# A change to a kernel

A Trainium2 kernel in raw Bass. Each change is traced through the code before it is run; then its result is given, and at the end why.

## The inputs

The reference program's inputs, by name, type and shape:

~~~text
x: float32 [8, 256, 128]
ctx_1024: float32 [8, 512, 128]
L0_attn_Wq: float32 [128, 128]
L0_attn_bq: float32 [128]
L0_attn_Wk: float32 [128, 128]
L0_attn_bk: float32 [128]
L0_attn_Wv: float32 [128, 128]
L0_attn_bv: float32 [128]
L0_attn_Wo: float32 [128, 128]
L0_attn_bo: float32 [128]
L0_xattn_Wq: float32 [128, 128]
L0_xattn_bq: float32 [128]
L0_xattn_Wk: float32 [128, 128]
L0_xattn_bk: float32 [128]
L0_xattn_Wv: float32 [128, 128]
L0_xattn_bv: float32 [128]
L0_xattn_Wo: float32 [128, 128]
L0_xattn_bo: float32 [128]
L0_ffn_router_w: float32 [8, 128]
L0_ffn_gate_w: float32 [8, 352, 128]
L0_ffn_up_w: float32 [8, 352, 128]
L0_ffn_down_w: float32 [8, 128, 352]
~~~

## The kernel

This version passes the check below. Parts that the changes do not touch are left out, as marked.

~~~python
from contextlib import ExitStack
import concourse.bass as bass
from concourse import mybir
F32 = mybir.dt.float32
F32R = mybir.dt.float32r
BF16 = mybir.dt.bfloat16
I32 = mybir.dt.int32
U32 = mybir.dt.uint32
ALU = mybir.AluOpType
ACT = mybir.ActivationFunctionType
AX = mybir.AxisListType
P = 128
LN_EPS = 1e-5
H, E = 16, 8
G, J = 4, 4
NP = 3
Q_SLOTS, K_SLOTS = 8, 5
K_FROM = (1, 2, 0)
U = H // 2
SCALE = 1.0 / float(E) ** 0.5
CEILING = 30.0
CH = 16
END = ("y2", "x2T", "lg", "ct")
# ... lines 24 to 38 stand in the diff
            + (("attended",) if 1 <= i < B else ()) + (("outputs0",) if 0 <= i < B else ()) + (("outputs1",) if 1 <= i <= B else ())
            + (("x1", "y1_statistics") if 0 <= i + 2 < B else ()) + (("x2", "y2_statistics") if 1 <= i <= B else ()))
def fill_numbers(B):
    at, count = {}, {"X": 0, "Y": 0}
    for i in range(-2, B + 1):
        for step, bank in ORDER:
            if step in parts(i, B):
                count[bank] += 1
                at[step, i] = count[bank]
    return at
def wait_apart(eng, w, sem, count):
    if isinstance(count, int):
        eng.wait_ge(sem, count)
        return
    eng.compute_val(count)
    eng.wait_ge(w["sem"], w["n"])
    eng.wait_ge(sem, count)
def routing_buffers(sb, QT, NE):
    r = {n: sb(n, [P, QT, NE]) for n in ("rank", "position", "mine")}
    r["chosen"] = sb("chosen", [P, QT, NE], BF16)
    r.update({n: sb(n, [P, QT]) for n in ("top", "first", "slot_f")})
    r["slot"] = sb("slot", [P, QT], U32)
    return r
def choose(V, link, r, route, logits):
    QT, NE = r["rank"].shape[1:]
    link(V.tensor_reduce(r["top"][:], logits, AX.X, ALU.max))
    for n in range(QT):
        last = V.scalar_tensor_tensor(r["rank"][:, n], logits[:, n], r["top"][:, n:n + 1], route["rank"], ALU.is_equal, ALU.mult)
    link(last)
    link(V.tensor_reduce(r["first"][:], r["rank"][:], AX.X, ALU.max))
    return V.tensor_tensor(r["chosen"][:], r["rank"][:], r["first"][:].unsqueeze(2).broadcast_to([P, QT, NE]), ALU.is_equal)
def count_chosen(mm, bank, r, w):
    NE = r["rank"].shape[2]
    first, second = r["chosen"][:, 0], r["chosen"][:, 1]
    earlier, ones = w["counting"][:, 0], w["counting"][:, 1]
    mm(bank[:, 0:NE], earlier, first)
    mm(bank[:, NE:2 * NE], earlier, second, True, False)
    mm(bank[:, NE:2 * NE], ones, first, False, True)
    mm(bank[:, 2 * NE:3 * NE], ones, first, True, False)
    return mm(bank[:, 2 * NE:3 * NE], ones, second, False, True)
def place_chosen(V, link, r, w, counts):
    QT, NE = r["rank"].shape[1:]
    link(V.tensor_tensor(r["position"][:], counts[:, 0:QT * NE].rearrange("p (t e) -> p t e", t=QT),
                         w["next_slot"][:].unsqueeze(1).broadcast_to([P, QT, NE]), ALU.add))
    link(V.tensor_tensor(w["next_slot"][:], w["next_slot"][:], counts[:, QT * NE:(QT + 1) * NE], ALU.add))
    link(V.tensor_tensor(r["mine"][:], r["position"][:], r["chosen"][:], ALU.mult))
    link(V.tensor_reduce(r["slot_f"][:], r["mine"][:], AX.X, ALU.add))
    return V.tensor_copy(r["slot"][:], r["slot_f"][:])
def list_buffers(sb, NE, NT):
    NS = NT + NE - 1
    r = {n: sb(n, [P, NE]) for n in ("tokens", "tiles", "ends", "before", "jump")}
    r.update({n: sb(n, [P, NS, NE]) for n in ("past", "jumps")})
    r.update({n: sb(n, [P, NS]) for n in ("expert_f", "jumped", "tile_f")})
    r["over"] = sb("over", [P, NE, NT])
    r["ahead"] = sb("ahead", [P, NE + 1])
    r["expert"] = sb("expert", [P, NS], I32)
    r["tile_at"] = sb("tile_at", [P, NS], I32)
    r["next_slot"] = sb("next_slot_int", [1, NE], I32)
    return r
def list_tiles(V, link, w):
# ... lines 99 to 101 left out
    link(V.tensor_tensor(r["tokens"][:], w["next_slot"][:], c["region"], ALU.subtract))
    V.memset(r["ahead"][:, NE:NE + 1], float(NE * (NT + 1)))
    link(V.tensor_tensor(r["over"][:], r["tokens"][:].unsqueeze(2).broadcast_to([P, NE, NT]),
                         c["steps"].unsqueeze(1).broadcast_to([P, NE, NT]), ALU.is_gt))
    link(V.tensor_reduce(r["tiles"][:], r["over"][:], AX.X, ALU.add))
    link(V.tensor_tensor_scan(r["ends"][:], c["ones8"], r["tiles"][:], 0.0, ALU.mult, ALU.add))
    link(V.tensor_tensor(r["past"][:], r["ends"][:].unsqueeze(1).broadcast_to([P, NS, NE]),
                         c["tile"].unsqueeze(2).broadcast_to([P, NS, NE]), ALU.is_le))
    link(V.tensor_reduce(r["expert_f"][:], r["past"][:], AX.X, ALU.add))
    V.tensor_scalar(r["expert"][:], r["expert_f"][:], float(NE - 1), None, ALU.min).then_inc(w["list_ready"], 1)
    link(V.tensor_tensor(r["before"][:], r["tiles"][:], r["ends"][:], ALU.subtract))
    link(V.tensor_tensor(r["ahead"][:, 0:NE], r["before"][:], c["region_tile"], ALU.add))
    link(V.tensor_tensor(r["jump"][:], r["ahead"][:, 1:NE + 1], r["ahead"][:, 0:NE], ALU.subtract))
    link(V.tensor_tensor(r["jumps"][:], r["past"][:], r["jump"][:].unsqueeze(1).broadcast_to([P, NS, NE]), ALU.mult))
    link(V.tensor_reduce(r["jumped"][:], r["jumps"][:], AX.X, ALU.add))
    link(V.scalar_tensor_tensor(r["tile_f"][:], r["jumped"][:], r["ahead"][:, 0:1], c["tile"], ALU.add, ALU.add))
# ... lines 118 to 126 left out
def attention(nc, ctx, w, io):
    B, S, D = io["x"].shape
    SC = io["ctxT"].shape[1] // B
    QT, KT = S // P, SC // P
    x_t = io["x"].rearrange("b (t p) d -> b p t d", p=P)
    at = fill_numbers(B)
    def number(step, i, back=0):
        return at[step, i - back]
    def x1T_of(b):
        return w["x1T"][:, bass.ds(b, 1)].rearrange("p b s -> p (b s)")
    def sb(name, shape, dt=F32):
        return ctx.enter_context(nc.sbuf_tensor(name, shape, dt))
    def sem(name):
        return w["whole"].enter_context(nc.semaphore(name))
# ... lines 141 to 144 left out
    v1 = sb("v1", [P, QT, D])
# ... lines 146 to 150 left out
    p1T = sb("p1T", [P, QT, S])
# ... lines 152 to 158 left out
    x1 = sb("x1", [P, QT, D])
    ctxb = sb("ctxb", [P, SC])
    qsplit = sb("qsplit", [P, NP, S], BF16)
    ksplit = sb("ksplit", [P, NP, SC], BF16)
    qrest = sb("qrest", [P, S])
    krest = sb("krest", [P, SC])
    sq = sb("sq", [P, S], BF16)
    sk = sb("sk", [P, SC], BF16)
# ... lines 167 to 176 left out
    aT = sb("aT", [P, S])
# ... lines 178 to 180 left out
    ve2 = sb("ve2", [P, QT])
    rstd2 = sb("rstd2", [P, QT])
    x2s = sb("x2s", [P, QT, D + 4])
    x2T = sb("x2T", [P, S])
    half = sb("half", [P, QT])
    warm = sb("warm_exp", [P, 1])
    NE = w["next_slot"].shape[1]
    r = routing_buffers(sb, QT, NE)
    qd = nc.dram_tensor("q_parts", [Q_SLOTS, P, S], BF16).ap()
    kd = nc.dram_tensor("k_parts", [K_SLOTS, P, SC], BF16).ap()
    step_of_numbers = sb("step_of_numbers", [P, QT, 4], I32)
    od = nc.dram_tensor("outputs_and_sums", [P, G, S], F32).ap()
    psS = ctx.enter_context(nc.psum_tensor("psS", [P, 2, J * S], F32))
    psO = ctx.enter_context(nc.psum_tensor("psO", [P, G, S], F32))
    psX = ctx.enter_context(nc.psum_tensor("psX", [P, 512], F32))
    psY = ctx.enter_context(nc.psum_tensor("psY", [P, 512], F32))
    ps = {"X": psX, "Y": psY}
    filled = {"X": sem("X_filled"), "Y": sem("Y_filled")}
    taken = {"X": sem("X_taken"), "Y": sem("Y_taken")}
    xT_in, xrow_in, ctx_in = sem("xT_in"), sem("xrow_in"), sem("ctx_in")
    xb_ready, rstd1_ready, x1b_ready, rstd2_ready = (
        sem(n) for n in ("xb_ready", "rstd1_ready", "x1b_ready", "rstd2_ready"))
    tokens_ready, routed, chosen_ready, slots_ready = (
        sem(n) for n in ("tokens_ready", "routed", "chosen_ready", "slots_ready"))
    next_ready, listed, filled_up = sem("next_slots_ready"), sem("listed"), sem("filled_up")
    half_set, rden_rows_ready = sem("half_set"), sem("rden_rows_ready")
    negmax_ready, shift_ready, rsum_ready = sem("negmax_ready"), sem("shift_ready"), sem("rsum_ready")
    t1_ready, st1_ready, mv1_ready, ve1_ready, x1_ready = (
        sem(n) for n in ("t1_ready", "st1_ready", "mv1_ready", "ve1_ready", "x1_ready"))
    t2_ready, st2_ready, mv2_ready, ve2_ready, x2_ready = (
        sem(n) for n in ("t2_ready", "st2_ready", "mv2_ready", "ve2_ready", "x2_ready"))
    qhigh_ready, khigh_ready, rden_ready = sem("qhigh_ready"), sem("khigh_ready"), sem("rden_ready")
    qmid_ready, kmid_ready, qlow_ready, klow_ready = (sem(n) for n in ("qmid_ready", "kmid_ready", "qlow_ready", "klow_ready"))
    w["banks_taken"] = [(taken[bank], max(n for (step, _), n in at.items() if BANK[step] == bank)) for bank in ("X", "Y")]
    o_out, att_in, aT_ready = sem("outputs_out"), sem("outputs_in"), sem("aT_ready")
    bv_ready, wvo_done, wvo_ready = sem("bv_cols_ready"), sem("wvo_done"), sem("wvo_ready")
    norms_ready, worst_ready, worst_all_ready = sem("norm_products_ready"), sem("worst_ready"), sem("worst_of_all_ready")
    prod = sb("norm_products", [P, B])
    worst = sb("worst", [P, 1])
    worst_all = sb("worst_all", [1, 1])
    sq_ready, sk_ready = sem("sq_ready"), sem("sk_ready")
    heads_ready, vaug_cleared = sem("heads_ready"), sem("vaug_cleared")
    kd_in, qd_in, kst_in, qst_in, qst_cleared = (sem(n) for n in ("kd_in", "qd_in", "kst_in", "qst_in", "qst_cleared"))
    QD_IN, KD_IN, QST_IN, KST_IN = 3 * 16, 2 * 16, 2 * 16, 3 * 16
    scores_done, probs_ready, pv_done, o_taken = (sem(n) for n in ("scores_done", "probs_ready", "pv_done", "o_taken"))
    block = w["block"]
    def rounds(eng, one):
        for i in range(-2, B + 1):
            one(i, i % 2, parts(i, B))
    @block.sync
    def _(sp):
        for dst, src in w["first_loads"]:
            sp.dma_start(dst, src).then_inc(w["first_in"], 16)
        load_x = lambda b: sp.dma_start(xTb[:], io["xT"][:, bass.ds(b * S, S)]).then_inc(xT_in, 16)
        load_rows = lambda b: sp.dma_start(xrow[:], x_t[bass.ds(b, 1)].rearrange("b p t d -> p (b t) d")).then_inc(xrow_in, 16)
        load_ctx = lambda b: sp.dma_start(ctxb[:], io["ctxT"][:, bass.ds(b * SC, SC)]).then_inc(ctx_in, 16)
# ... lines 237 to 246 stand in the diff
            if "attended" in steps:
                sp.wait_ge(o_taken, 2 * i)
                if i > 1:
                    sp.wait_ge(att_in, 32 * (i - 1))
                sp.dma_start(od, oS[:]).then_inc(o_out, 16)
            if i == 0:
                sp.wait_ge(w["empty_ready"], 2)
                for dst, src in w["background"]:
                    sp.dma_start(dst, src).then_inc(w["background_in"], 16)
            if "attended" in steps:
                sp.wait_ge(o_out, 16 * i)
                if i > 1:
                    sp.wait_ge(aT_ready, i - 1)
# ... lines 260 to 268 stand in the diff
                    sp.wait_ge(kst_in, KST_IN * (i + 1))
                sp.wait_ge(klow_ready, i + 2)
                for first in range(0, K_SLOTS, NP):
                    n = min(NP, K_SLOTS - first)
                    sp.dma_start(kd[first:first + n].rearrange("n p s -> p n s"), ksplit[:, 0:n]).then_inc(kd_in, 16)
                if i >= 0:
                    sp.wait_ge(qst_in, QST_IN * (i + 1))
                sp.wait_ge(qlow_ready, i + 2)
                for first in range(0, Q_SLOTS, NP):
                    n = min(NP, Q_SLOTS - first)
                    sp.dma_start(qd[first:first + n].rearrange("n p s -> p n s"), qsplit[:, 0:n]).then_inc(qd_in, 16)
                sp.wait_ge(kd_in, KD_IN * (i + 2))
                if i >= 1:
                    sp.wait_ge(scores_done, CH * i)
                k_rows = kd.rearrange("n (r u) s -> (n r) (u s)", u=U)
                for n, first in enumerate(K_FROM):
# ... lines 285 to 299 stand in the diff
        def mm_whole(out_, l, r, start=True, stop=True, **k):
            return nc.tensor.matmul(out_, l, r, start=start, stop=stop, **k)
        def mm_columns(out_, l, r, start=True, stop=True):
            for n in range(P // 32):
                last = mm_whole(out_[32 * n:32 * n + 32], l[:, 32 * n:32 * n + 32], r, start, stop,
                          tile_position=(0, 32 * n), skip_group_check=True)
            return last
        def turn_columns(out_, l, ident):
            return mm_columns(out_, l, ident)
        def step(name, i, p):
            beside_scores = 0 <= i < B
            mm = mm_columns if beside_scores else mm_whole
            turn = turn_columns if beside_scores else nc.tensor.transpose
            bank = ps[BANK[name]]
            fill = number(name, i)
            if fill > 1:
                pe.wait_ge(taken[BANK[name]], fill - 1)
            if name == "qk1":
                pe.wait_ge(xT_in, 16 * (i + 3))
                mm(bank[:, 0:S], w["wq1"], xTb[:])
                last = mm(bank[:, S:2 * S], w["wk1"], xTb[:])
            elif name == "v1":
                if i == -2:
                    pe.wait_ge(wvo_ready, 1)
                for n in range(QT):
                    last = mm(bank[:, n * D:(n + 1) * D], xTb[:, n * P:(n + 1) * P], wvo[:, 0])
            elif name == "s1":
                if i == -2:
                    pe.wait_ge(w["sem"], w["n"])
                    mm(psO[:, 0, 0:D], w["wv1T"], w["wo1"])
                    pe.wait_ge(bv_ready, 1)
                    mm(psO[:, 0, D:2 * D], bv_cols[:], w["wo1"]).then_inc(wvo_done, 1)
                pe.wait_ge(taken[BANK["qk1"]], number("qk1", i))
                for n in range(QT):
                    last = mm(bank[:, n * S:(n + 1) * S], qkT1[:, 0, n * P:(n + 1) * P], qkT1[:, 1, :])
            elif name == "p1T":
                for kt in range(QT):
                    for n in range(QT):
                        last = turn(bank[:, kt * S + n * P:kt * S + (n + 1) * P],
                                                   p1[:, n, kt * P:(kt + 1) * P], w["ident"])
            elif name == "y1":
                pe.wait_ge(taken[BANK["v1"]], number("v1", i))
                for n in range(QT):
                    for kt in range(QT):
                        last = mm(bank[:, n * D:(n + 1) * D], p1T[:, kt, n * P:(n + 1) * P], v1[:, kt, :], start=kt == 0, stop=kt == QT - 1)
            elif name == "x1T":
                pe.wait_ge(x1_ready, i + 3)
                for n in range(QT):
                    last = turn(bank[:, n * P:(n + 1) * P], x1[:, n, :], w["ident"])
            elif name == "q2":
                pe.wait_ge(taken[BANK["x1T"]], number("x1T", i, 1))
                last = mm(bank[:, 0:S], w["wq2"][:], x1T_of(i + 1))
            elif name == "k2":
                pe.wait_ge(ctx_in, 16 * (i + 2))
                last = mm(bank[:], w["wk2"][:], ctxb[:])
            elif name == "v2":
                for n in range(KT):
                    last = mm(bank[:, n * D:(n + 1) * D], ctxb[:, n * P:(n + 1) * P], w["wv2"][:])
            elif name == "nq":
                if i == -1:
                    pe.wait_ge(heads_ready, 1)
                pe.wait_ge(sq_ready, i + 2)
                last = mm(bank[:, 0:S], w["heads"][:], sq[:])
            elif name == "nk":
                pe.wait_ge(sk_ready, i + 2)
                last = mm(bank[:], w["heads"][:], sk[:])
            elif name == "y2":
                pe.wait_ge(aT_ready, i)
                for n in range(QT):
                    last = mm(bank[:, n * D:(n + 1) * D], aT[:, n * P:(n + 1) * P], w["wo2"][:])
            elif name == "x2T":
# ... lines 371 to 373 left out
            elif name == "ct":
                pe.wait_ge(chosen_ready, i)
                last = count_chosen(mm, bank, r, w)
            elif name in ("T0", "T1"):
                n = int(name == "T1")
# ... lines 379 to 381 left out
            elif name == "aT":
                pe.wait_ge(taken[BANK["T1"]], number("T1", i))
                for n in range(QT):
                    last = nc.tensor.transpose(bank[:, n * P:(n + 1) * P], att_rows[:, n].rearrange("p e h -> p (e h)"), w["ident"])
            elif name == "worst":
                pe.wait_ge(worst_ready, 1)
                last = nc.tensor.transpose(bank[0:1, 0:P], worst[:], w["ident"])
            else:
                pe.wait_ge(taken[BANK["x2T"]], number("x2T", i))
                for n in range(QT):
                    last = mm(bank[:, NE * n:NE * (n + 1)], x2T[:, n * P:(n + 1) * P], w["router"][:])
            last.then_inc(filled[BANK[name]], 1)
# ... lines 394 to 415 left out
        def one(i, p, steps):
            cross = 0 <= i < B
            for c in range(CH):
                if cross and c + 1 < CH:
                    scores(i, p, c + 1)
                if cross and c == CH - 1 and "k2" in steps:
                    scores(i + 1, 1 - p, 0)
                for name, _ in SLOTS.get(c, ()):
                    if name in steps:
# ... lines 425 to 433 left out
    def _(act):
        def one(i, p, steps):
            cross = 0 <= i < B
            for c in range(CH):
# ... lines 438 to 443 left out
                if c == EXP_BEFORE["qk1"] and "qk1" in steps:
                    bank = ps[BANK["qk1"]]
                    act.wait_ge(filled[BANK["qk1"]], number("qk1", i))
                    nc.scalar.activation(qkT1[:, 0, :], bank[:, 0:S], ACT.Identity, bias=w["bcol"][:, 0:1])
                    nc.scalar.activation(qkT1[:, 1, :], bank[:, S:2 * S], ACT.Identity,
                                         bias=w["bcol"][:, 1:2]).then_inc(taken[BANK["qk1"]], 1)
# ... lines 450 to 452 left out
                if c == EXP_BEFORE["s1"] and "s1" in steps:
                    act.wait_ge(shift_ready, i + 3)
                    for n in range(QT):
                        last = nc.scalar.activation(p1[:, n, :], ps[BANK["s1"]][:, n * S:(n + 1) * S], ACT.Exp, scale=SCALE,
                                                    bias=shift1[:, n:n + 1], accum_out=sum1[:, n:n + 1])
                    last.then_inc(taken[BANK["s1"]], 1)
# ... lines 459 to 468 left out
    def _(dve):
        V = nc.vector
        def read(name, i):
            dve.wait_ge(filled[BANK[name]], number(name, i))
            return ps[BANK[name]]
        def took(name, ins):
            ins.then_inc(taken[BANK[name]], 1)
        def split(name, i, dst, rest, n, bias, high_ready):
            bank = read(name, i)
            V.tensor_scalar(dst[:, 0, :], bank[:, 0:n], bias, None, ALU.add).then_inc(high_ready, 1)
            dve.wait_ge(high_ready, i + 2)
            took(name, V.scalar_tensor_tensor(rest[:], bank[:, 0:n], bias, dst[:, 0, :], ALU.add, ALU.subtract))
        def statistics(src, src_ready, st, st_ready, mv, mv_ready, ve, ve_ready, count):
# ... lines 482 to 490 left out
            V.tensor_scalar(ve[:], mv[:, :, 1], LN_EPS, None, ALU.add).then_inc(ve_ready, 1)
# ... lines 492 to 494 left out
        def step(name, i, p):
            if name == "k2":
                if i >= 0:
                    dve.wait_ge(kd_in, KD_IN * (i + 1))
                    dve.wait_ge(sk_ready, i + 1)
                split("k2", i, ksplit, krest, SC, w["bcol"][:, 3:4], khigh_ready)
            elif name == "q2":
                if i >= 0:
                    dve.wait_ge(qd_in, QD_IN * (i + 1))
                    dve.wait_ge(sq_ready, i + 1)
                split("q2", i, qsplit, qrest, S, w["bcol"][:, 2:3], qhigh_ready)
            elif name == "v2":
# ... lines 507 to 509 left out
                took(name, V.tensor_tensor(vaug[:, 1 - p, :, :, 0:E], bank[:].rearrange("p (t h e) -> p t h e", t=KT, h=H),
                                           w["bv2"][:].rearrange("p (h e) -> p h e", h=H).unsqueeze(1).broadcast_to([P, KT, H, E]),
                                           ALU.add))
            elif name == "v1":
                took(name, V.tensor_tensor(v1[:], read(name, i)[:, 0:QT * D].rearrange("p (t d) -> p t d", t=QT),
                                           wvo[:, 1:2].broadcast_to([P, QT, D]), ALU.add))
            elif name == "y2":
                bank = read(name, i)
                dve.wait_ge(x1b_ready, i)
                V.tensor_tensor(t2[:], bank[:, 0:QT * D].rearrange("p (t d) -> p t d", t=QT), x1b_of(i - 1), ALU.add).then_inc(t2_ready, 1)
                dve.wait_ge(t2_ready, i)
                dve.sem_inc(taken[BANK[name]], 1)
            elif name == "y2_statistics":
                statistics(t2, t2_ready, st2, st2_ready, mv2, mv2_ready, ve2, ve2_ready, i)
            elif name == "s1":
                bank = read(name, i)
                V.tensor_reduce(negmax1[:], bank[:].rearrange("p (t k) -> p t k", t=QT), AX.X, ALU.max,
                                negate=True).then_inc(negmax_ready, 1)
                dve.wait_ge(negmax_ready, i + 3)
                V.tensor_scalar(shift1[:], negmax1[:], SCALE, None, ALU.mult).then_inc(shift_ready, 1)
            elif name == "nq":
                took(name, V.tensor_reduce(w["qnorm"][:, bass.ds(i + 1, 1)], read(name, i)[:, 0:S], AX.X, ALU.max))
            elif name == "nk":
                took(name, V.tensor_reduce(w["knorm"][:, bass.ds(i + 1, 1)], read(name, i)[:], AX.X, ALU.max))
            elif name == "p1T":
                bank = read(name, i)
                V.reciprocal(rsum1[:], sum1[:]).then_inc(rsum_ready, 1)
                took(name, V.tensor_copy(p1T[:].rearrange("p t d -> p (t d)"), bank[:]))
            elif name == "x2T":
                took(name, V.tensor_copy(x2T[:], read(name, i)[:, 0:S]))
            elif name == "y1":
                bank = read(name, i)
                dve.wait_ge(xb_ready, i + 3)
                dve.wait_ge(rsum_ready, i + 3)
                for n in range(QT):
                    last = V.scalar_tensor_tensor(t1[:, n, :], bank[:, n * D:(n + 1) * D], rsum1[:, n:n + 1], xb[:, n, :],
                                                  ALU.mult, ALU.add)
                last.then_inc(t1_ready, 1)
                dve.wait_ge(t1_ready, i + 3)
                dve.sem_inc(taken[BANK[name]], 1)
            elif name == "y1_statistics":
                statistics(t1, t1_ready, st1, st1_ready, mv1, mv1_ready, ve1, ve1_ready, i + 3)
            elif name in ("T0", "T1"):
                n = int(name == "T1")
# ... lines 554 to 556 left out
                took(name, V.tensor_tensor(att_rows[:, n].rearrange("p e h -> p h e"), T[:, :, 0:E],
                                           rden_rows[:, n, :].unsqueeze(2).broadcast_to([P, H, E]), ALU.mult))
            elif name == "aT":
                V.tensor_copy(aT[:], read(name, i)[:, 0:S]).then_inc(aT_ready, 1)
                dve.wait_ge(aT_ready, i)
                dve.sem_inc(taken[BANK[name]], 1)
            elif name == "worst":
                bank = read(name, i)
                V.tensor_reduce(worst_all[:], bank[0:1, 0:P], AX.X, ALU.max).then_inc(worst_all_ready, 1)
                dve.wait_ge(worst_all_ready, 1)
                dve.sem_inc(taken[BANK[name]], 1)
                V.tensor_scalar(w["unbounded"][:], worst_all[:], 0.98 * (CEILING / SCALE) ** 2, 0.0,
                                ALU.is_le, ALU.is_equal).then_inc(w["decided"], 1)
            elif name in ("lg", "ct"):
                links = [0 if name == "lg" else 3]
# ... lines 572 to 576 left out
                if name == "lg":
                    choose(V, link, r, w["route_consts"], bank[:, 0:NE * QT].rearrange("p (t e) -> p t e", t=QT)).then_inc(chosen_ready, 1)
                    dve.sem_inc(taken[BANK[name]], 1)
                else:
                    if i > 1:
                        dve.wait_ge(w["scattered"], 32 * (i - 1))
                    place_chosen(V, link, r, w, bank).then_inc(slots_ready, 1)
                    dve.sem_inc(taken[BANK[name]], 1)
                    if i == B - 1:
                        V.tensor_copy(w["list"]["next_slot"][:], w["next_slot"][0:1]).then_inc(next_ready, 1)
                    assert links[0] == ROUTE_LINKS
            elif name == "attended":
                dve.wait_ge(att_in, 32 * i)
                V.reciprocal(rden[:], oT[:, 1]).then_inc(rden_ready, 1)
                dve.wait_ge(rden_ready, i)
                V.tensor_tensor(aT[:], oT[:, 0], rden[:], ALU.mult).then_inc(aT_ready, 1)
            elif name == "x1":
                dve.wait_ge(rstd1_ready, i + 3)
                if i > -2:
                    dve.wait_ge(x1b_ready, i + 2)
                for n in range(QT):
                    last = V.tensor_scalar(x1[:, n, :], t1[:, n, :], mv1[:, n, 0:1], rstd1[:, n:n + 1], ALU.subtract, ALU.mult)
                last.then_inc(x1_ready, 1)
            elif name == "x2":
                dve.wait_ge(rstd2_ready, i)
                if i >= 2:
                    dve.wait_ge(w["scattered"], 32 * (i - 1))
                for n in range(QT):
                    last = V.tensor_scalar(x2s[:, n, 0:D], t2[:, n, :], mv2[:, n, 0:1], rstd2[:, n:n + 1], ALU.subtract, ALU.mult)
                last.then_inc(x2_ready, 1)
            elif name == "outputs0":
                if i >= 1:
                    dve.wait_ge(o_out, 16 * i)
                outputs(0, CH * i + 8)
            elif name == "outputs1":
                outputs(1, CH * i)
                if i == B:
                    V.tensor_tensor(prod[:], w["qnorm"][:], w["knorm"][:], ALU.mult).then_inc(norms_ready, 1)
                    dve.wait_ge(norms_ready, 1)
                    V.tensor_reduce(worst[:], prod[:], AX.X, ALU.max).then_inc(worst_ready, 1)
            elif name == "x1T":
                took(name, V.tensor_copy(x1T_of(i + 2), read(name, i)[:, 0:S]))
        def x1b_of(b):
            return w["x1b"][:, bass.ds(b, 1)].rearrange("p b t d -> p (b t) d")
        def one(i, p, steps):
            for name in DVE_ORDER:
                if name in steps:
                    step(name, i, p)
        dve.wait_ge(w["sem"], w["n"])
        dve.wait_ge(w["first_in"], 16 * len(w["first_loads"]))
        V.tensor_scalar(bv_cols[:], w["route_consts"]["ones"], w["bcol"][:, 4:5], None, ALU.mult).then_inc(bv_ready, 1)
        V.tensor_copy(w["heads"][:], w["same_head"]).then_inc(heads_ready, 1)
        V.tensor_copy(w["counting"][:, 0], w["route_consts"]["earlier"])
        V.tensor_copy(w["counting"][:, 1], w["route_consts"]["ones"])
        V.tensor_copy(w["next_slot"][:], w["route_consts"]["region"])
        rounds(dve, one)
        steps = [0]
        def link(ins):
            steps[0] += 1
            ins.then_inc(listed, 1)
            dve.wait_ge(listed, steps[0])
        list_tiles(V, link, w)
    @block.gpsimd
# ... lines 640 to 678 stand in the diff
            pool.wait_ge(x2_ready, i)
            for n in range(QT):
                Q.indirect_dma_start(out=w["slots"], out_offset=bass.IndirectOffsetOnAxis(ap=r["slot"][:, n:n + 1], axis=0),
                                     in_=x2s[:, n, :], in_offset=None).then_inc(w["scattered"], 16)
        def x1b_of(b):
            return w["x1b"][:, bass.ds(b, 1)].rearrange("p b t d -> p (b t) d")
        Q.memset(half[:], -0.5).then_inc(half_set, 1)
        Q.memset(qst[:].rearrange("p b u h s -> p (b u h s)").bitcast(F32), 0.0).then_inc(qst_cleared, 1)
        Q.memset(vaug[:, :, :, :, 2 * E:32], 0.0).then_inc(vaug_cleared, 1)
        Q.memset(vaug[:, :, :, :, E:2 * E], 1.0).then_inc(vaug_cleared, 1)
        Q.memset(w["empty"][:, 0:D], 0.0).then_inc(w["empty_ready"], 1)
        Q.iota(w["empty"][:, D:D + 4].bitcast(I32), [[0, 4]], base=B * S, channel_multiplier=1).then_inc(w["empty_ready"], 1)
        numbers = x2s[:, :, D:D + 4].bitcast(I32)
        Q.iota(numbers, [[P, QT], [0, 4]], base=0, channel_multiplier=1).then_inc(tokens_ready, 1)
        Q.iota(step_of_numbers[:], [[0, QT], [0, 4]], base=S, channel_multiplier=0)
        pool.wait_ge(w["sem"], w["n"])
        rounds(pool, one)
        pool.wait_ge(filled_up, 16 * NE)
        scatter(B)
def exact_attention(nc, ctx, w, io):
    B, S, D = io["x"].shape
    SC = io["ctxT"].shape[1] // B
    QT, KT = S // P, SC // P
    CHUNKS, MAXIMA = G * KT, H * QT
    def sb(name, shape, dt=F32):
        return ctx.enter_context(nc.sbuf_tensor(name, shape, dt))
    def sem(name):
        return w["whole"].enter_context(nc.semaphore("e_" + name))
    ctxb = sb("e_ctxb", [P, SC])
    qsplit = sb("e_qsplit", [P, 2, S], F32R)
    ksplit = sb("e_ksplit", [P, 2, SC], F32R)
    kst = sb("e_kst", [P, G, SC], F32R)
    qst = sb("e_qst", [P, G, J, S], F32R)
    vaug = sb("e_vaug", [P, KT, H, 32])
    m2 = sb("e_maxima", [P, QT, J, G])
    msplit = sb("e_msplit", [H, 2, S], F32R)
    p2 = sb("e_p2", [P, 2, J * S])
    oS = sb("e_oS", [P, G, S])
    rden = sb("e_rden", [P, QT, H])
    att = sb("e_att", [P, QT, E, H])
    aT = sb("e_aT", [P, S])
    t2 = sb("e_t2", [P, QT, D])
    st2 = sb("e_st2", [P, QT, 6])
    mv2 = sb("e_mv2", [P, QT, 2])
    ve2 = sb("e_ve2", [P, QT])
    rstd2 = sb("e_rstd2", [P, QT])
    x2s = sb("e_x2s", [P, QT, D + 4])
    numbers = x2s[:, :, D:D + 4].bitcast(I32)
    step_of_numbers = sb("e_step_of_numbers", [P, QT, 4], I32)
    NE = w["next_slot"].shape[1]
    r = routing_buffers(lambda name, shape, dt=F32: sb("e_" + name, shape, dt), QT, NE)
    x2T = sb("e_x2T", [P, S])
    half = sb("e_half", [P, QT])
    qd = nc.dram_tensor("e_q_parts", [2, P, S], F32).ap()
    kd = nc.dram_tensor("e_k_parts", [2, P, SC], F32).ap()
    md = nc.dram_tensor("e_m_parts", [H, 2, S], F32).ap()
# ... lines 735 to 739 left out
    names = ("q2", "k2", "v2", "mT", "T0", "T1", "aT", "y2", "x2T", "lg", "ct")
# ... lines 741 to 748 left out
    tokens_ready, chosen_ready, slots_ready = sem("tokens_ready"), sem("chosen_ready"), sem("slots_ready")
# ... lines 750 to 753 left out
    def for_batches(eng, one, prepare=lambda: None, finish=lambda: None):
        eng.wait_ge(w["decided"], 1)
        flag = eng.value_load(w["unbounded"][0:1, 0:1], min_val=0, max_val=1)
        with eng.If(flag > 0):
# ... lines 758 to 760 left out
            with eng.Fori(0, B) as b:
                eng.wait_ge(start, b + CLEARED)
                one(b)
            eng.wait_ge(start, B + CLEARED)
# ... lines 765 to 771 left out
    def _(sp):
        def one(b):
            sp.dma_start(ctxb[:], io["ctxT"][:, bass.ds(b * SC, SC)]).then_inc(ctx_in, 16)
            sp.wait_ge(took["k2"], b + 1)
            sp.dma_start(kd.rearrange("c p s -> p c s"), ksplit[:].bitcast(F32)).then_inc(kd_in, 16)
            sp.wait_ge(took["q2"], b + 1)
            sp.dma_start(qd.rearrange("c p s -> p c s"), qsplit[:].bitcast(F32)).then_inc(qd_in, 16)
# ... lines 779 to 799 left out
        for_batches(sp, one, finish=finish)
    @block.tensor
    def _(pe):
        def mm(out_, l, r, start_=True, stop=True, **k):
            return nc.tensor.matmul(out_, l, r, start=start_, stop=stop, **k)
        def one(b):
            x1T_b = w["x1T"][:, bass.ds(b, 1)].rearrange("p b s -> p (b s)")
            pe.wait_ge(ctx_in, 16 * (b + 1))
            mm(psY[:], w["wk2"][:], ctxb[:]).then_inc(done["k2"], 1)
            mm(psX[:, 0:S], w["wq2"][:], x1T_b).then_inc(done["q2"], 1)
            pe.wait_ge(took["q2"], b + 1)
            for t in range(KT):
                last = mm(psX[:, t * D:(t + 1) * D], ctxb[:, t * P:(t + 1) * P], w["wv2"][:])
            last.then_inc(done["v2"], 1)
            pe.wait_ge(took["k2"], b + 1)
            pe.wait_ge(took["v2"], b + 1)
# ... lines 816 to 840 left out
            for n, (name, bank) in enumerate((("T0", psX), ("T1", psY))):
# ... lines 842 to 844 left out
            pe.wait_ge(took["T1"], b + 1)
            for n in range(QT):
                last = nc.tensor.transpose(psX[:, n * P:(n + 1) * P], att[:, n].rearrange("p e h -> p (e h)"), w["ident"])
            last.then_inc(done["aT"], 1)
            pe.wait_ge(took["aT"], b + 1)
            for n in range(QT):
                last = mm(psY[:, n * D:(n + 1) * D], aT[:, n * P:(n + 1) * P], w["wo2"][:])
            last.then_inc(done["y2"], 1)
# ... lines 853 to 855 left out
            last.then_inc(done["x2T"], 1)
            pe.wait_ge(took["x2T"], b + 1)
            for n in range(QT):
                last = mm(psY[:, NE * n:NE * (n + 1)], x2T[:, n * P:(n + 1) * P], w["router"][:])
            last.then_inc(done["lg"], 1)
            pe.wait_ge(chosen_ready, b + 1)
            count_chosen(mm, psX, r, w).then_inc(done["ct"], 1)
# ... lines 863 to 873 left out
    def _(dve):
# ... lines 875 to 880 left out
        def one(b):
# ... lines 882 to 889 left out
            def split(name, dst, bank, n, bias):
                read(name, bank)
                link(V.tensor_scalar(dst[:, 0, :], bank[:, 0:n], bias, None, ALU.add))
                V.scalar_tensor_tensor(dst[:, 1, :], bank[:, 0:n], bias, dst[:, 0, :].bitcast(F32),
                                       ALU.add, ALU.subtract).then_inc(took[name], 1)
            split("k2", ksplit, psY, SC, w["bcol"][:, 3:4])
            split("q2", qsplit, psX, S, w["bcol"][:, 2:3])
            V.tensor_tensor(vaug[:, :, :, 0:E], read("v2", psX)[:].rearrange("p (t h e) -> p t h e", t=KT, h=H),
                            w["bv2"][:].rearrange("p (h e) -> p h e", h=H).unsqueeze(1).broadcast_to([P, KT, H, E]),
                            ALU.add).then_inc(took["v2"], 1)
            for n in range(MAXIMA):
                g, j, t = n // (J * QT), n // QT % J, n % QT
                dve.wait_ge(max_done, MAXIMA * b + n + 1)
                V.tensor_reduce(m2[:, t, j, g:g + 1], (psY, psX)[n % 2][:], AX.X, ALU.max).then_inc(max_taken, 1)
            read("mT", psY)
            link(V.tensor_scalar(msplit[:, 0, :], psY[0:H, 0:S], -1.0, None, ALU.mult))
            V.scalar_tensor_tensor(msplit[:, 1, :], psY[0:H, 0:S], -1.0, msplit[:, 0, :].bitcast(F32),
                                   ALU.mult, ALU.subtract).then_inc(took["mT"], 1)
            dve.wait_ge(pv_done, CHUNKS * (b + 1))
            V.tensor_copy(oS[:], psO[:]).then_inc(o_taken, 1)
            for n, (name, bank) in enumerate((("T0", psX), ("T1", psY))):
                T = read(name, bank)[:].rearrange("p (h c) -> p h c", c=32)
                link(V.reciprocal(rden[:, n, :], T[:, :, E]))
                V.tensor_tensor(att[:, n].rearrange("p e h -> p h e"), T[:, :, 0:E], rden[:, n, :].unsqueeze(2).broadcast_to([P, H, E]),
                                ALU.mult).then_inc(took[name], 1)
            V.tensor_copy(aT[:], read("aT", psX)[:, 0:S]).then_inc(took["aT"], 1)
            link(V.tensor_tensor(t2[:], read("y2", psY)[:, 0:QT * D].rearrange("p (t d) -> p t d", t=QT),
                                 w["x1b"][:, bass.ds(b, 1)].rearrange("p b t d -> p (b t) d"), ALU.add))
# ... lines 918 to 923 left out
            V.tensor_scalar(ve2[:], mv2[:, :, 1], LN_EPS, None, ALU.add).then_inc(ve2_ready, 1)
            dve.wait_ge(rstd2_ready, b + 1)
            for n in range(QT):
                last = V.tensor_scalar(x2s[:, n, 0:D], t2[:, n, :], mv2[:, n, 0:1], rstd2[:, n:n + 1], ALU.subtract, ALU.mult)
            last.then_inc(x2_ready, 1)
            V.tensor_copy(x2T[:], read("x2T", psX)[:, 0:S]).then_inc(took["x2T"], 1)
            choose(V, link, r, w["route_consts"],
                   read("lg", psY)[:, 0:NE * QT].rearrange("p (t e) -> p t e", t=QT)).then_inc(chosen_ready, 1)
            place_chosen(V, link, r, w, read("ct", psX)).then_inc(slots_ready, 1)
            assert links[0] == LINKS
            dve.wait_ge(w["scattered"], 32 * (b + 1 + B))
            dve.sem_inc(start, 1)
        def finish():
            V.tensor_copy(w["list"]["next_slot"][:], w["next_slot"][0:1]).then_inc(next_ready, 1)
            steps = [0]
            def link(ins):
                steps[0] += 1
                ins.then_inc(listed, 1)
                dve.wait_ge(listed, steps[0])
# ... lines 943 to 945 left out
    def _(pool):
        Q = nc.gpsimd
        def prepare():
            pool.wait_ge(w["scattered"], 32 * B)
            Q.memset(vaug[:, :, :, E:32], 0.0).then_inc(vaug_cleared, 1)
            pool.wait_ge(vaug_cleared, 1)
            Q.memset(vaug[:, :, :, E:E + 1], 1.0).then_inc(start, 1)
            Q.memset(half[:], -0.5).then_inc(start, 1)
            Q.iota(numbers, [[P, QT], [0, 4]], base=-S, channel_multiplier=1).then_inc(start, 1)
            Q.iota(step_of_numbers[:], [[0, QT], [0, 4]], base=S, channel_multiplier=0).then_inc(start, 1)
        def one(b):
            Q.tensor_tensor(numbers, numbers, step_of_numbers[:], ALU.add).then_inc(tokens_ready, 1)
            pool.wait_ge(ve2_ready, b + 1)
            Q.tensor_tensor(rstd2[:], ve2[:], half[:], ALU.pow).then_inc(rstd2_ready, 1)
            wait_apart(pool, w, slots_ready, b + 1)
            pool.wait_ge(tokens_ready, b + 1)
            for n in range(QT):
                Q.indirect_dma_start(out=w["slots"], out_offset=bass.IndirectOffsetOnAxis(ap=r["slot"][:, n:n + 1], axis=0),
                                     in_=x2s[:, n, :], in_offset=None).then_inc(w["scattered"], 16)
        for_batches(pool, one, prepare)
def experts_buffers(nc, ctx, w, NS, D, F):
    FC = w["down"].shape[2]
    def sb(name, shape, dt=F32):
        return ctx.enter_context(nc.sbuf_tensor(name, shape, dt))
# ... lines 970 to 973 left out
def experts(nc, ctx, w, io):
    out = io["out"].rearrange("b s d -> (b s) d")
    NTOK, D = out.shape
# ... lines 977 to 980 left out
    def sem(name):
        return w["whole"].enter_context(nc.semaphore("x_" + name))
# ... lines 983 to 1001 left out
    def _(dve):
        V = nc.vector
        V.memset(hid[:], 0.0).then_inc(hid_cleared, 1)
        def hidden(s):
# ... lines 1006 to 1008 left out
            V.tensor_tensor(hid[:, s % 2, 0:F], silu[:, s % 2, :], psU[:, s % 2, 0:F], ALU.mult).then_inc(hid_ready, 1)
        def normed(s):
            dve.wait_ge(rstd3_ready, s + 1)
            V.tensor_scalar(y3[:, s], t3[:, s % 3], mv3[:, s % 3, 0:1], rstd3[:, s % 3:s % 3 + 1],
                            ALU.subtract, ALU.mult).then_inc(y3_ready, 1)
        def summed(s):
# ... lines 1015 to 1017 left out
            V.tensor_tensor(t3[:, q], psY[:, s % 2, 0:D], xs[:, s, 0:D], ALU.add).then_inc(t3_ready, 1)
# ... lines 1019 to 1023 left out
            V.tensor_scalar(ve3[:, q:q + 1], mv3[:, q, 1:2], LN_EPS, None, ALU.add).then_inc(ve3_ready, 1)
# ... lines 1025 to 1107 left out
    def _(sp):
        sp.wait_ge(w["background_in"], 16 * len(w["background"]))
        sp.wait_ge(w["list_ready"], 2)
        sp.wait_ge(w["scattered"], 32 * NT // 2)
# ... lines 1112 to 1117 left out
    def _(pool):
        Q = nc.gpsimd
        Q.memset(half3[:], -0.5).then_inc(half_set, 1)
        pool.wait_ge(half_set, 1)
        for s in range(NS + 1):
            if s < NS:
                q = s % 3
                pool.wait_ge(ve3_ready, s + 1)
                Q.tensor_tensor(rstd3[:, q:q + 1], ve3[:, q:q + 1], half3[:], ALU.pow).then_inc(rstd3_ready, 1)
            if s >= 1:
                pool.wait_ge(y3_ready, s)
                pool.wait_ge(tile_in[(s - 1) % RING], 16 * ((s - 1) // RING + 1))
                Q.indirect_dma_start(out=out, out_offset=bass.IndirectOffsetOnAxis(ap=xs[:, s - 1, D:D + 1].bitcast(U32), axis=0),
# ... lines 1131 to 1133 left out
def decoder_layer(nc, x, xT, ctxT, first_weights, weights, bias_rows, gate_up, down, out):
    B, S, D = x.shape
    NT = B * S // P
# ... lines 1137 to 1139 left out
    with ExitStack() as whole:
        def sb(name, shape, dt=F32):
            return whole.enter_context(nc.sbuf_tensor(name, shape, dt))
# ... lines 1143 to 1154 left out
        columns(weights_sb, [(w, n, D) for n in ("wv1T", "wo1", "wq2", "wk2", "wv2", "wo2")]
                + [(w, "router", NE), (w, "same_head", P), (route, "earlier", P), (route, "ones", P),
                   (route, "region", NE), (route, "region_tile", NE), (route, "rank", NE), (route, "ones8", NE), (route, "steps", NT), (route, "tile", NS)])
        columns(rows_sb, [(w, "bo1", D), (w, "bv2", D), (w, "bo2", D)])
        w["route_consts"] = route
        w["qnorm"], w["knorm"] = sb("qnorm", [P, B]), sb("knorm", [P, B])
        w["x1b"] = sb("x1b", [P, B, S // P, D])
        w["x1T"] = sb("x1T", [P, B, S])
# ... lines 1163 to 1165 left out
        w["scattered"] = whole.enter_context(nc.semaphore("rows_scattered"))
# ... lines 1167 to 1182 left out
        w["sem"] = whole.enter_context(nc.semaphore("weights_in"))
# ... lines 1184 to 1195 left out
def _laid_out(x, ctx_1024, **inputs):
    import numpy as np
    plain = np.ascontiguousarray
    B, S, D = x.shape
    NE, F, _ = inputs["L0_ffn_gate_w"].shape
    NT = B * S // P
    out = {"x": plain(x), "xT": plain(x.reshape(B * S, D).T), "ctxT": plain(ctx_1024.reshape(-1, D).T)}
# ... lines 1203 to 1243 left out
~~~

## The check

Each version is built for the chip and then run in the instruction-level simulator with its race detector on. The run must end, and the outputs must be finite and agree with the reference within bounds. A version can fail by a data race, a semaphore race, a deadlock, NaN or inf, wrong values, a read of memory that it has not written, or a refusal by the build. The simulator fills memory that was never written with NaN and refuses most reads of bytes that still belong to an earlier tile.

## Change 1, to the kernel above

~~~diff
--- before.py
+++ after.py
@@ -24,15 +24,15 @@
 PROJ = ("q2", "k2", "v2", "nq", "nk")
 SELF = ("qk1", "v1", "s1", "p1T", "y1", "x1T")
 TURN = ("T0", "T1", "aT")
-SLOTS = {0: (("q2", "Y"), ("k2", "X")), 1: (("qk1", "Y"), ("T0", "X"), ("T1", "Y")), 2: (("aT", "X"), ("worst", "Y")),
-         3: (("s1", "Y"), ("v2", "X")), 5: (("v1", "Y"), ("p1T", "X")), 7: (("y2", "Y"),), 8: (("y1", "X"),), 10: (("x2T", "X"),),
-         11: (("nq", "Y"),), 12: (("lg", "X"),), 13: (("nk", "Y"),), 14: (("ct", "X"),), 15: (("x1T", "Y"),)}
+SLOTS = {0: (("k2", "X"),), 1: (("T0", "X"), ("T1", "Y")), 2: (("aT", "X"), ("worst", "Y"), ("qk1", "Y")), 3: (("q2", "X"),),
+         4: (("s1", "Y"), ("v2", "X")), 6: (("p1T", "Y"), ("v1", "X")), 8: (("y2", "X"),), 9: (("y1", "Y"),), 11: (("nk", "Y"), ("x2T", "X")),
+         13: (("lg", "X"), ("nq", "Y")), 15: (("ct", "X"), ("x1T", "Y"))}
 ORDER = tuple(s for n in range(CH) for s in SLOTS.get(n, ()))
 BANK = dict(ORDER)
 SLOT = {step: n for n, steps in SLOTS.items() for step, _ in steps}
-EXP_BEFORE = {"qk1": 2, "s1": 4}
-DVE_ORDER = ("outputs1", "T0", "T1", "aT", "worst", "q2", "k2", "s1", "v2", "attended", "v1", "p1T", "y2", "y2_statistics", "y1", "x2", "outputs0",
-             "x2T", "y1_statistics", "nq", "lg", "x1", "nk", "ct", "x1T")
+EXP_BEFORE = {"qk1": 3, "s1": 5}
+DVE_ORDER = ("outputs1", "T0", "T1", "aT", "worst", "k2", "q2", "s1", "v2", "attended", "v1", "p1T", "outputs0", "y2", "y2_statistics", "y1", "x2",
+             "y1_statistics", "nk", "x2T", "x1", "lg", "nq", "ct", "x1T")
 def parts(i, B):
     return ((END if 1 <= i <= B else ()) + (PROJ if 0 <= i + 1 < B else ()) + (SELF if 0 <= i + 2 < B else ())
             + (TURN if i == B else ()) + (("worst",) if i == B else ())
@@ -237,10 +237,15 @@
         load_x(0)
         load_rows(0)
         load_ctx(0)
+        def load_next_x(i):
+            if i + 3 < B:
+                sp.wait_ge(filled[BANK["v1"]], number("v1", i))
+                load_x(i + 3)
+        def load_next_rows(i):
+            if i + 3 < B:
+                sp.wait_ge(xb_ready, i + 3)
+                load_rows(i + 3)
         def one(i, p, steps):
-            if "qk1" in steps and i > -2:
-                sp.wait_ge(xb_ready, i + 2)
-                load_rows(i + 2)
             if i == B:
                 sp.wait_ge(next_ready, 1)
                 fill_up(sp, w, range(NE // 2), QT + 1, filled_up)
@@ -260,9 +265,9 @@
                 for n in range(2):
                     rows = od.rearrange("(j r) g s -> r g j s", j=J)[E * n:E * n + E]
                     sp.dma_start(oT[:, n], rows.rearrange("e g j s -> (e g) j s")).then_inc(att_in, 16)
-            if "qk1" in steps and i > -2:
-                sp.wait_ge(filled[BANK["v1"]], number("v1", i, 1))
-                load_x(i + 2)
+            if i == -2:
+                load_next_x(i)
+                load_next_rows(i)
             if "k2" in steps:
                 q = 1 - p
                 if i >= 0:
@@ -285,15 +290,17 @@
                     at, size = 3 * 16 * n, 16 * min(NP, Q_SLOTS - 3 * n)
                     sp.dma_start(kst[at:at + size, q].rearrange("p u s -> p (u s)"),
                                  k_rows[16 * first:16 * first + size]).then_inc(kst_in, 16)
+                load_next_x(i)
+                if i + 2 < B:
+                    sp.wait_ge(filled[BANK["v2"]], number("v2", i))
+                    load_ctx(i + 2)
+                load_next_rows(i)
                 sp.wait_ge(qd_in, QD_IN * (i + 2))
                 if i == -1:
                     sp.wait_ge(qst_cleared, 1)
                 for half in range(2):
                     sp.dma_start(qst[half:P:2, q, :, half, :],
                                  qd.rearrange("n (e h u) s -> h (n e) (u s)", h=2, u=U)[half]).then_inc(qst_in, 16)
-                if i + 2 < B:
-                    sp.wait_ge(filled[BANK["v2"]], number("v2", i))
-                    load_ctx(i + 2)
         rounds(sp, one)
     @block.tensor
     def _(pe):
@@ -640,39 +647,42 @@
     def _(pool):
         Q = nc.gpsimd
         def one(i, p, steps):
+            if "k2" in steps:
+                pool.wait_ge(taken[BANK["k2"]], number("k2", i))
+                Q.tensor_copy(ksplit[:, 1, :], krest[:]).then_inc(kmid_ready, 1)
+                pool.wait_ge(kmid_ready, i + 2)
+                Q.tensor_tensor(ksplit[:, 2, :], krest[:], ksplit[:, 1, :], ALU.subtract).then_inc(klow_ready, 1)
+            if i > 1 and "y2" in steps:
+                scatter(i - 1)
             if "qk1" in steps:
                 pool.wait_ge(xrow_in, 16 * (i + 3))
                 if i > -2:
                     pool.wait_ge(t1_ready, i + 2)
                 Q.tensor_tensor(xb[:], xrow[:], w["bo1"][:].unsqueeze(1).broadcast_to([P, QT, D]), ALU.add).then_inc(xb_ready, 1)
             if "k2" in steps:
+                if i >= 0:
+                    pool.wait_ge(filled[BANK["nk"]], number("nk", i, 1))
+                Q.tensor_tensor(sk[:], ksplit[:, 0, :], ksplit[:, 0, :], ALU.mult).then_inc(sk_ready, 1)
                 pool.wait_ge(taken[BANK["q2"]], number("q2", i))
                 Q.tensor_copy(qsplit[:, 1, :], qrest[:]).then_inc(qmid_ready, 1)
-            if i > 1 and "y2" in steps:
-                scatter(i - 1)
-            if "k2" in steps:
-                pool.wait_ge(taken[BANK["k2"]], number("k2", i))
-                Q.tensor_copy(ksplit[:, 1, :], krest[:]).then_inc(kmid_ready, 1)
                 pool.wait_ge(qmid_ready, i + 2)
                 Q.tensor_tensor(qsplit[:, 2, :], qrest[:], qsplit[:, 1, :], ALU.subtract).then_inc(qlow_ready, 1)
-                pool.wait_ge(kmid_ready, i + 2)
-                Q.tensor_tensor(ksplit[:, 2, :], krest[:], ksplit[:, 1, :], ALU.subtract).then_inc(klow_ready, 1)
-                if i >= 0:
-                    for name in ("nq", "nk"):
-                        pool.wait_ge(filled[BANK[name]], number(name, i, 1))
-                Q.tensor_tensor(sq[:], qsplit[:, 0, :], qsplit[:, 0, :], ALU.mult).then_inc(sq_ready, 1)
-                Q.tensor_tensor(sk[:], ksplit[:, 0, :], ksplit[:, 0, :], ALU.mult).then_inc(sk_ready, 1)
-            if i > 1 and "y2" in steps:
-                pool.wait_ge(w["scattered"], 32 * (i - 1))
-                Q.tensor_tensor(numbers, numbers, step_of_numbers[:], ALU.add).then_inc(tokens_ready, 1)
             if "y2" in steps:
                 pool.wait_ge(ve2_ready, i)
                 Q.tensor_tensor(rstd2[:], ve2[:], half[:], ALU.pow).then_inc(rstd2_ready, 1)
             if "qk1" in steps:
                 pool.wait_ge(ve1_ready, i + 3)
                 Q.tensor_tensor(rstd1[:], ve1[:], half[:], ALU.pow).then_inc(rstd1_ready, 1)
+            if "k2" in steps:
+                if i >= 0:
+                    pool.wait_ge(filled[BANK["nq"]], number("nq", i, 1))
+                Q.tensor_tensor(sq[:], qsplit[:, 0, :], qsplit[:, 0, :], ALU.mult).then_inc(sq_ready, 1)
+            if "qk1" in steps:
                 pool.wait_ge(x1_ready, i + 3)
                 Q.tensor_tensor(x1b_of(i + 2), x1[:], w["bo2"][:].unsqueeze(1).broadcast_to([P, QT, D]), ALU.add).then_inc(x1b_ready, 1)
+            if i > 1 and "y2" in steps:
+                pool.wait_ge(w["scattered"], 32 * (i - 1))
+                Q.tensor_tensor(numbers, numbers, step_of_numbers[:], ALU.add).then_inc(tokens_ready, 1)
         def scatter(i):
             pool.wait_ge(slots_ready, i)
             pool.wait_ge(tokens_ready, i)
~~~

### Trace

1. Hunks in order.
 - Tables: `SLOTS` re-times and re-banks steps. q2, v1, y2 move to X; p1T, y1 move to Y; k2, v2, x2T, lg, ct stay X. `EXP_BEFORE` becomes 3 and 5. `DVE_ORDER` swaps k2/q2, moves outputs0 before y2, y1_statistics and nk ahead of x2T, and x1 before lg.
 - SP top: `load_next_x`, `load_next_rows` fetch batch i+3 (`xTb`, `xrow`, `xT_in`, `xrow_in`); the old row load goes.
 - SP middle: the old x load goes; the i == -2 case appears.
 - SP k2 block: next x, ctx and rows loads come before the `qst` loads.
 - Pool: k split first, then scatter, xb, sk, q split, rstd2, rstd1, sq, x1b, numbers. The nq and nk waits are separated.

2. Does each bank's DVE order match PE's?
 - PE on X: k2, T0, aT, q2, v2, v1, y2, x2T, lg, ct. DVE on X: T0, aT, k2, q2, v2, v1, y2, x2T, lg, ct. T0 and aT exist only at i = B, where PROJ is absent, so the mismatch never occurs.
 - PE on Y: T1, worst, qk1, s1, p1T, y1, nk, nq, x1T. DVE and ACT take them in that sequence; qk1 and s1 are taken by ACT.
 - Numbers come from `fill_numbers` over the same ORDER, and `pe.wait_ge(taken[BANK[name]], fill - 1)` follows them. `banks_taken` is computed from the same table.

3. p1T has no explicit wait for `p1`. Its Y predecessor is now s1, so fill - 1 is s1's number, incremented by ACT's last Exp. That orders both `p1` and the bank. y1's predecessor on Y is p1T, so the `p1T` buffer is copied before y1 reads it; `v1` is covered by `pe.wait_ge(taken[BANK["v1"]], number("v1", i))`. s1 waits explicitly on qk1.

4. Does DVE, taking v1 before p1T while PE issues p1T before v1, form a cycle? PE p1T needs ACT s1, which needs `shift_ready` from DVE s1, earlier in DVE_ORDER. PE v1 needs v2 taken, also earlier. DVE attended needs `att_in` 32*i, which SP issues before its k2 block of round i. No cycle. At i = -2, v1 also needs `wvo_ready`; its producer is not printed, but `wvo_done` is raised inside s1, before p1T and v1.

5. PE against ACT in a scored round. PE issues scores(3), then qk1 in slot 2; ACT reads qk1 after exp 3. Slot 3 issues scores(4), then q2, needing k2 taken and x1T(i-1). Slot 4 issues scores(5), whose buffer was freed by exp 3. Then s1; ACT waits for the shift after exp 5, and DVE reaches s1 after k2 and q2, both already issued by PE. Slot 6 issues scores(7), needing exp 5, which ACT issues before its s1 work. The body of `scores` is left out; with the two halves of `psS` this order holds.

6. outputs0 now stands before y2: can DVE wait there for PV chunks that PE cannot reach?
 - It waits for 16*i + 8 PV chunks. PE's y2 at slot 8 needs v1 taken and `aT_ready` i, both earlier in DVE_ORDER. y1 at slot 9 needs p1T and v1 taken, also earlier.
 - The first PE waits on work after outputs0 are nk (y1 taken) and x2T (y2 taken) in slot 11.
 - Where PV is issued is not printed, but chunk 7 would have to be delayed past slot 11 to block. `o_out` 16*i is implied by `att_in` 32*i, already waited for in attended.

7. SP input loads.
 - i = -2: v1(-2) filled, load x 1; `xb_ready` 1, load rows 1. i = -1: x 2 after v1(-1), rows 2 after `xb_ready` 2. Middle i = 0: x 3, rows 3. Last: i = B-4 loads B-1; at i = B-3 the guard stops.
 - qk1 at i waits `xT_in` 16*(i+3), batch i+2: at i = -1 that is 32, met by the load from round -2. Pool's `xrow_in` has the same arithmetic.
 - Overwriting: v1 is the last reader of `xTb`; qk1's matmuls were completed before s1 by the qk1 take. The row load waits for the xb that consumed the old rows. One load is in flight on each of `xT_in` and `xrow_in`, so a later load cannot fill an earlier load's count, the case that the Trainium skill's DMA page warns of.

8. Can delaying `qst` behind v1(i), v2(i) and xb(i) deadlock? PE needs the new `qst` for scores(i+1, 0) in slot 15, after v1 in slot 6. Pool xb(i) needs `t1_ready` i+2 from round i-1, rows loaded in round i-1, and scatter(i-1), whose slots come from ct in round i-1. DVE k2(i) needs `kd_in` 32*(i+1) and q2(i) needs `qd_in` 48*(i+1), both from SP's round i-1. Nothing reaches forward. `load_ctx(i + 2)` still waits for v2(i), after k2(i) on PE; k2(i+1) needs `ctx_in` 16*(i+3), which matches.

9. Pool against DVE.
 - DVE x2 waits for rstd2, and Pool makes it before waiting for `ve1_ready`, which DVE raises after x2. Good.
 - nk needs `sk_ready`, made before rstd2. DVE x1 needs rstd1, made before sq. nq needs sq, whose own wait is for nq(i-1). Pool x1b waits for x1, after which DVE does lg and nq; PE nq needs sq, already done.
 - The numbers update is last. DVE x2 and ct wait on `scattered` 32*(i-1), issued early by Pool in round i, so nothing waits for the update until scatter(i). Tokens: 1 initially, i after round i, B at the final `scatter(B)`.

10. Reuse of split buffers. `ksplit` and `krest`: DVE k2 waits `kd_in` and `sk_ready` i+1; kd went out after klow. `qsplit`: `qd_in` and `sq_ready` i+1. `sk` is read only by nk and waits for nk(i-1); `sq` likewise for nq. Pool's `ksplit[:, 2]` reads the middle part after `kmid_ready`, satisfying the GPSIMD rule against relying on program order between Pool instructions.

11. DVE reordering. y1_statistics follows y1, which waited for `t1_ready`; x1 waits for rstd1, hence for the statistics. x2T's copy waits for its fill, whose matmul follows x2. `x2T` is overwritten after lg(i-1), taken earlier on DVE. `aT` is overwritten by attended(i) after y2(i-1) was read. Most of these close on printed waits.

12. Operands: no new instruction form appears; Pool touches no PSUM. Column ranges fit 512 in either bank; y1's two column groups run one after another in Y, so clearing written bits loses no open sum.

13. Weighing. No printed order breaks. The riskiest new access is `load_next_x` overwriting `xTb` a round ahead; it is closed by `sp.wait_ge(filled[BANK["v1"]], number("v1", i))`. The remaining doubt is in the unprinted PV issue points and v2's waits. The forecast is that the run ends with correct values.

Verdict before the run: it passes the check (chance of passing: 88 in 100).

### Result

The version passed the check. It also gave the right result on a Trainium2 chip.

## Why change 1 passed

A near version deadlocked:

~~~text
DeadlockException: Deadlock detected!
simulate(): machine quiescent with 33 timeline(s) still parked — deadlock:
  core 0 I-3387: parked on SemWait { wait: SyncWait { sync_type: semaphore, id: 108, ant_name: Some("Y_filled"), wait_mode: sem_ge_imm, wait_value: Some(6), wait_reg: None }, receive_overhead_ns: 8 }
  core 0 I-378: parked on SemWait { wait: SyncWait { sync_type: semaphore, id: 111, ant_name: Some("xT_in"), wait_mode: sem_ge_imm, wait_value: Some(32), wait_reg: None }, receive_overhead_ns: 29 }
[cut]
~~~

From that version to this one:

~~~diff
--- before.py
+++ after.py
@@ -238,9 +238,12 @@
         load_rows(0)
         load_ctx(0)
-        def load_self(i):
-            sp.wait_ge(filled[BANK["v1"]], number("v1", i, 1))
-            load_x(i + 2)
-            sp.wait_ge(xb_ready, i + 2)
-            load_rows(i + 2)
+        def load_next_x(i):
+            if i + 3 < B:
+                sp.wait_ge(filled[BANK["v1"]], number("v1", i))
+                load_x(i + 3)
+        def load_next_rows(i):
+            if i + 3 < B:
+                sp.wait_ge(xb_ready, i + 3)
+                load_rows(i + 3)
         def one(i, p, steps):
             if i == B:
@@ -263,6 +266,7 @@
                     rows = od.rearrange("(j r) g s -> r g j s", j=J)[E * n:E * n + E]
                     sp.dma_start(oT[:, n], rows.rearrange("e g j s -> (e g) j s")).then_inc(att_in, 16)
-            if "qk1" in steps and "k2" not in steps and i > -2:
-                load_self(i)
+            if i == -2:
+                load_next_x(i)
+                load_next_rows(i)
             if "k2" in steps:
                 q = 1 - p
@@ -287,9 +291,9 @@
                     sp.dma_start(kst[at:at + size, q].rearrange("p u s -> p (u s)"),
                                  k_rows[16 * first:16 * first + size]).then_inc(kst_in, 16)
-                if "qk1" in steps:
-                    load_self(i)
+                load_next_x(i)
                 if i + 2 < B:
                     sp.wait_ge(filled[BANK["v2"]], number("v2", i))
                     load_ctx(i + 2)
+                load_next_rows(i)
                 sp.wait_ge(qd_in, QD_IN * (i + 2))
                 if i == -1:
~~~

The change puts q2 behind qk1 on PE: `SLOTS` lists qk1 in slot 2 and q2 in slot 3. The danger is therefore an x load that stands behind q2's results on SP.

SP's k2 block waits for `sp.wait_ge(qlow_ready, i + 2)`. Pool raises that only after q2 is taken. In round -1, q2 on PE stands behind `pe.wait_ge(xT_in, 16 * (i + 3))`, which is 32.

The near version issued that same round's x, `load_x(i + 2)`, from `load_self(i)` after the kst loads, so after the `qlow_ready` wait. The ring is SP waiting for `qlow_ready` 1, q2 behind qk1, and qk1 waiting for x batch 1, which SP has not issued. A second ring runs through the rows, which `load_self` issued at the same place: in round -1 Pool's xb waits for `xrow_in` 32 ahead of the q split that raises `qlow_ready`.

The message fits. `xT_in` 32 is qk1 at i = -1. `Y_filled` 6 is its fill: round -2 fills Y five times (qk1, s1, p1T, y1, x1T). The waiter is likely ACT's qk1 read.

This version loads one round ahead. `if i == -2:` with `load_next_x(i)` and `load_next_rows(i)` issues x and rows of batch 1 before any k2 block, and later rounds issue `load_x(i + 3)`. That load still stands behind its round's `qlow_ready` wait and then waits for v1 of its own round, but its consumer is the next round's qk1. The kernel before the change had q2 ahead of qk1 in `SLOTS`, and it issued both the x load and the row load ahead of SP's k2 block.

The trace in hindsight. The forecast was right. Step 7 decided it: qk1 at i = -1 needs `xT_in` 32, "met by the load from round -2", which recounts correctly.

The cover is partial. Step 5 put q2 behind qk1, and step 8 looked for rings, but neither followed `qlow_ready` to q2 to qk1 to `xT_in`, or `qlow_ready` through Pool's order to xb and `xrow_in`. Step 13 ranked the overwriting of `xTb` highest, while the neighbouring failure was a deadlock over when that load is issued.

Steps 4, 5 and 6 leaned on left-out lines: the producer of `wvo_ready`, the body of `scores`, and the PV issue points with the body of `outputs`. The passing run settles these for the tested shapes.

To carry over. When a change reorders two matmul steps on PE, follow each queue that both loads an input for one and waits for the other's result. Where the step it loads for now stands ahead of the other on PE, that round's load must not stand behind that round's wait on the queue, in the first trip as well.
